# Vector engine's layer loop: spread matrices built two chunks ahead across ring halves and iterations, PSUM results consumed in pairs of chunks

A Trainium2 kernel in raw Bass, reviewed for correctness before it was run.

## The reference

~~~python
import numpy as np
import jax
import jax.numpy as jnp
def _softmax(x, axis=-1):
    return jax.nn.softmax(x, axis=axis)
def _gelu(x):
    return jax.nn.gelu(x, approximate=True)
def _silu(x):
    return jax.nn.silu(x)
def _sigmoid(x):
    return jax.nn.sigmoid(x)
def _layernorm(x, axis=-1, eps=1e-05):
    m = jnp.mean(x, axis=axis, keepdims=True)
    v = jnp.var(x, axis=axis, keepdims=True)
    return (x - m) / jnp.sqrt(v + eps)
def _scatter_add(tgt, idx, src, axis=0):
    return tgt.at[idx].add(src)
def _segment_sum(src, seg, n):
    return jax.ops.segment_sum(src, seg, n)
kernel_name = 'mk_rec_standalone_d1_rec_r8_f56a24'
def setup_inputs(seed: int=0):
    np.random.seed(seed)
    _w = jnp.asarray
    def _rec_inputs():
        import jax
        import jax.numpy as jnp
        _rk = jax.random.key(seed)
        r_users = jax.random.randint(jax.random.fold_in(_rk, 1), (1024,), 19, 49991, jnp.int32)
        return r_users
    r_users = _rec_inputs()
    def _L0_rec_setup():
        import jax, jax.numpy as jnp
        import numpy as np
        NUM_USERS = 6250
        NUM_ITEMS = 12500
        N_NODES = NUM_USERS + NUM_ITEMS
        NNZ = 250000
        LATENT = 64
        MINI = 16
        N_LAYERS = 3
        BATCH = 1024
        def _propagate(all_emb, rows, cols, vals):
            acc = all_emb
            x = all_emb
            for _ in range(N_LAYERS):
                x = jax.ops.segment_sum(vals[:, None] * x[cols], rows, num_segments=N_NODES)
                acc = acc + x
            return acc / (N_LAYERS + 1)
        def _upsample_nearest(x):
            idx = jnp.arange(LATENT) * MINI // LATENT
            return x[:, idx]
        key = jax.random.key(seed)
        ks = jax.random.split(key, 10)
        return {'emb_user': 0.1 * jax.random.normal(ks[0], (NUM_USERS, LATENT), jnp.float32), 'emb_item': 0.1 * jax.random.normal(ks[1], (NUM_ITEMS, LATENT), jnp.float32), 'bias_user': jnp.zeros((NUM_USERS, 1), jnp.float32), 'bias_item': jnp.zeros((NUM_ITEMS, 1), jnp.float32), 'mm_emb_user': 0.1 * jax.random.normal(ks[2], (NUM_USERS, MINI), jnp.float32), 'mm_emb_item': 0.1 * jax.random.normal(ks[3], (NUM_ITEMS, MINI), jnp.float32), 'graph_vals': jax.random.uniform(ks[4], (NNZ,), jnp.float32) / 32.0, 'users': jax.random.randint(ks[5], (BATCH,), 0, NUM_USERS, jnp.int32), 'graph_rows': jax.random.randint(ks[6], (NNZ,), 0, N_NODES, jnp.int32), 'graph_cols': jax.random.randint(ks[7], (NNZ,), 0, N_NODES, jnp.int32)}
    _L0_rec_all = _L0_rec_setup()
    _L0_rec_in = {k: v for k, v in _L0_rec_all.items() if k in ('emb_user', 'emb_item', 'bias_user', 'bias_item', 'mm_emb_user', 'mm_emb_item', 'graph_vals', 'graph_rows', 'graph_cols')}
    del _L0_rec_all
    return {'r_users': r_users, 'L0_rec_emb_user': _L0_rec_in['emb_user'], 'L0_rec_emb_item': _L0_rec_in['emb_item'], 'L0_rec_bias_user': _L0_rec_in['bias_user'], 'L0_rec_bias_item': _L0_rec_in['bias_item'], 'L0_rec_mm_emb_user': _L0_rec_in['mm_emb_user'], 'L0_rec_mm_emb_item': _L0_rec_in['mm_emb_item'], 'L0_rec_graph_vals': _L0_rec_in['graph_vals'], 'L0_rec_graph_rows': _L0_rec_in['graph_rows'], 'L0_rec_graph_cols': _L0_rec_in['graph_cols']}
def reference(r_users, L0_rec_emb_user, L0_rec_emb_item, L0_rec_bias_user, L0_rec_bias_item, L0_rec_mm_emb_user, L0_rec_mm_emb_item, L0_rec_graph_vals, L0_rec_graph_rows, L0_rec_graph_cols):
    import jax
    import jax.numpy as jnp
    def _L0_rec_ref(emb_user, emb_item, bias_user, bias_item, mm_emb_user, mm_emb_item, graph_vals, users, graph_rows, graph_cols):
        import jax, jax.numpy as jnp
        import numpy as np
        NUM_USERS = 6250
        NUM_ITEMS = 12500
        N_NODES = NUM_USERS + NUM_ITEMS
        NNZ = 250000
        LATENT = 64
        MINI = 16
        N_LAYERS = 3
        BATCH = 1024
        def _propagate(all_emb, rows, cols, vals):
            acc = all_emb
            x = all_emb
            for _ in range(N_LAYERS):
                x = jax.ops.segment_sum(vals[:, None] * x[cols], rows, num_segments=N_NODES)
                acc = acc + x
            return acc / (N_LAYERS + 1)
        def _upsample_nearest(x):
            idx = jnp.arange(LATENT) * MINI // LATENT
            return x[:, idx]
        all_emb = jnp.concatenate([emb_user, emb_item], axis=0)
        light_out = _propagate(all_emb, graph_rows, graph_cols, graph_vals)
        all_users, all_items = (light_out[:NUM_USERS], light_out[NUM_USERS:])
        mm_all = jnp.concatenate([mm_emb_user, mm_emb_item], axis=0)
        mm_out = _propagate(mm_all, graph_rows, graph_cols, graph_vals)
        mm_users, mm_items = (mm_out[:NUM_USERS], mm_out[NUM_USERS:])
        users_emb = all_users[users] + _upsample_nearest(mm_users[users])
        items_emb = all_items + _upsample_nearest(mm_items)
        rating = users_emb @ items_emb.T
        rating = rating + bias_user[users] + bias_item.T
        return jax.nn.sigmoid(rating)
    y = _L0_rec_ref(L0_rec_emb_user, L0_rec_emb_item, L0_rec_bias_user, L0_rec_bias_item, L0_rec_mm_emb_user, L0_rec_mm_emb_item, L0_rec_graph_vals, r_users, L0_rec_graph_rows, L0_rec_graph_cols)
    return y
_drawn_inputs = setup_inputs
def setup_inputs(seed=0):
    import zlib
    import numpy as np
    out = dict(_drawn_inputs(seed))
    spreads = {'L0_rec_bias_user': (0.0, 0.44), 'L0_rec_bias_item': (0.0, 0.1)}
    factors = {'L0_rec_emb_user': 8.0,
     'L0_rec_emb_item': 8.0,
     'L0_rec_mm_emb_user': 8.0,
     'L0_rec_mm_emb_item': 8.0,
     'L0_rec_graph_vals': 8.0}
    for name, (base, spread) in spreads.items():
        noise = np.random.default_rng([zlib.crc32(name.encode()), seed]).standard_normal(out[name].shape)
        drawn = base * np.exp(spread * noise) if base else spread * noise
        out[name] = jnp.asarray(drawn.astype(out[name].dtype))
    for name, factor in factors.items():
        out[name] = (out[name] * factor).astype(out[name].dtype)
    return out
~~~

## The kernel before

This version passed the check below.

~~~python
from contextlib import ExitStack
import concourse.bass as bass
from concourse import mybir
FP32 = mybir.dt.float32
BF16 = mybir.dt.bfloat16
I32 = mybir.dt.int32
ALU = mybir.AluOpType
ACT = mybir.ActivationFunctionType
AX = mybir.AxisListType
P = 128
USERS, ITEMS, F, MINI = 6250, 12500, 64, 16
NODES = USERS + ITEMS
NNZ = 250000
BATCH = 1024
LAYERS = 3
TILES = -(-NODES // P)
TABLE = TILES * P
ZERO_ROW = TABLE - 1
TW = TILES + TILES % 2
SG = 14
SORT_ITERS = -(-NNZ // (P * 2 * SG))
T = SORT_ITERS * 2 * SG
EDGES = T * P
LAST_E = NNZ - (P - 1) * T
UNITS = 2
UNIT = P // UNITS
LG = 8
RING = 2 * LG
K_LEAST = -(-(EDGES + TILES * (UNIT - 1)) // P)
LAYER_ITERS = -(-K_LEAST // RING)
K = LAYER_ITERS * RING
UCOLS = -(-K * UNITS // P)
R_SLOTS = 8
PS_SLOTS = 4
UTILES = -(-USERS // P)
U_LANES = USERS - (UTILES - 1) * P
I_FIRST = UTILES * P - USERS
I_TILES = (NODES // P) - UTILES
I_LAST = NODES - (NODES // P) * P
NB = 500
MT = BATCH // P
def build(nc, users, emb_u, emb_i, bias_u, bias_i, mm_u, mm_i, vals, rows, cols, out):
    table = nc.dram_tensor("table", [TABLE, F], FP32)
    slots = nc.dram_tensor("slots", [P * K, 4], I32)
    unit_map = nc.dram_tensor("unit_map", [P, UCOLS], I32)
    user_rows = nc.dram_tensor("user_rows", [P * UTILES, F], FP32)
    table_v = table.rearrange("(p t) f -> p (t f)", p=P)
    slots_v = slots.rearrange("(p k) w -> p (k w)", p=P)
    out_v = out.rearrange("(p m) n -> p m n", m=MT)
    with ExitStack() as ctx:
        def sb(name, shape, dt):
            return ctx.enter_context(nc.sbuf_tensor(name, shape, dt))
        def sem(name):
            return ctx.enter_context(nc.semaphore(name))
        arena = sb("arena", [P, ITEMS], FP32)
        payload = arena[:, 0:4 * T].rearrange("p (t w) -> p t w", w=4)
        payload_i = payload.bitcast(I32)
        rows_i = arena[:, 4 * T:5 * T].bitcast(I32)
        cols_i = arena[:, 5 * T:6 * T].bitcast(I32)
        resident = arena[:, 0:4 * (K + RING)].bitcast(I32).rearrange("p (k w) -> p k w", w=4)
        below = arena[:, 4 * (K + RING):ITEMS].bitcast(BF16)[:, 0:UCOLS * TILES].rearrange(
            "p (j t) -> p j t", t=TILES)
        items_t = arena[0:F + 1, :]
        rated = sb("rated", [P, MT, NB], FP32)
        flat = rated[:, :, :].rearrange("p m n -> p (m n)")
        vals_f = flat[:, 0:T]
        bits = flat[:, T:2 * T].bitcast(I32)
        new = sb("new", [P, TILES * F], FP32)
        total = sb("total", [P, TILES * F], FP32)
        new3 = new[:, :].rearrange("p (t f) -> p t f", f=F)
        mini = sb("mini", [P, TILES, MINI], FP32)
        fill_sb = sb("fill_sb", [P, K // RING, 4], I32)
        unit_off = sb("unit_off", [1, P * UCOLS], I32)
        gathered = sb("gathered", [P, RING, F], FP32)
        spread = sb("spread", [P, R_SLOTS, P], FP32)
        ring = sb("ring", [P, 2, LG, 4], I32)
        ring_f = ring[:, :, :, :].bitcast(FP32)
        pay = sb("pay", [P, 2, SG, 4], I32)
        pay_f = pay[:, :, :, :].bitcast(FP32)
        keys = sb("keys", [P, 2, SG], FP32)
        onehot = sb("onehot", [P, 2 * SG, TW], BF16)
        picked = sb("picked", [P, SG, TW], BF16)
        rank = sb("rank", [P, 2, SG], FP32)
        rank_i = sb("rank_i", [P, SG], I32)
        rank_lo = sb("rank_lo", [P, SG], I32)
        rank_hi = sb("rank_hi", [P, SG], I32)
        place = sb("place", [P, 2, SG], I32)
        iota_i = sb("iota_i", [P, TW], I32)
        lane_i = sb("lane_i", [P, 1], I32)
        lane_f = sb("lane_f", [P, 1], FP32)
        iota_t = sb("iota_t", [P, TW], BF16)
        iota_l = sb("iota_l", [P, P], FP32)
        ident = sb("ident", [P, P], FP32)
        ones = sb("ones", [P, P], BF16)
        earlier = sb("earlier", [P, P], BF16)
        not_earlier = sb("not_earlier", [P, P], BF16)
        zeros = sb("zeros", [P, TW], FP32)
        zeros_b = sb("zeros_b", [P, TW], BF16)
        ones_row = sb("ones_row", [1, P], FP32)
        filled = sb("filled", [P, TW], I32)
        units = sb("units", [P, TW], FP32)
        upto = sb("upto", [P, TW], FP32)
        base = sb("base", [P, 2, TW], FP32)
        unit_no = sb("unit_no", [P, UCOLS], I32)
        unit_tile = sb("unit_tile", [P, UCOLS], FP32)
        unit_word = sb("unit_word", [P, UCOLS], I32)
        who = sb("who", [P, MT], I32)
        who_f = sb("who_f", [P, 4, MT], FP32)
        who_i = sb("who_i", [P, 4, MT], I32)
        who_bias = sb("who_bias", [P, MT], FP32)
        who_emb = sb("who_emb", [P, MT, F], FP32)
        users_t = sb("users_t", [F + 1, MT, P], FP32)
        istage = sb("istage", [P, 2, 4 * F], FP32)
        psum = ctx.enter_context(nc.psum_tensor("psum", [P, 8, 512], FP32))
        counts = psum[:, 0, 0:TW]
        running = psum[:, 1, 0:2 * TW]
        s_const = sem("s_const")
        s_blank = sem("s_blank")
        s_rows = sem("s_rows")
        s_cols = sem("s_cols")
        s_vals = sem("s_vals")
        s_emb = sem("s_emb")
        s_mini = sem("s_mini")
        s_x0 = sem("s_x0")
        s_dve = sem("s_dve")
        s_ready = sem("s_ready")
        s_fill = sem("s_fill")
        s_filled = sem("s_filled")
        s_hot = sem("s_hot")
        s_key = sem("s_key")
        s_hotused = sem("s_hotused")
        s_base = sem("s_base")
        s_oh = sem("s_oh")
        s_ranked = sem("s_ranked")
        s_read = sem("s_read")
        s_copy = sem("s_copy")
        s_conv = sem("s_conv")
        s_place = sem("s_place")
        s_scat = [sem(f"s_scat{h}") for h in range(2)]
        s_pace = sem("s_pace")
        s_dvepace = sem("s_dvepace")
        s_uword = sem("s_uword")
        s_umap = sem("s_umap")
        s_uoff = sem("s_uoff")
        s_table = sem("s_table")
        s_tot = sem("s_tot")
        s_clean = sem("s_clean")
        s_head = sem("s_head")
        s_rest = sem("s_rest")
        s_pay = sem("s_pay")
        s_g = [sem(f"s_g{c}") for c in range(RING)]
        s_spread = sem("s_spread")
        s_chunk = sem("s_chunk")
        s_add = sem("s_add")
        s_who = sem("s_who")
        s_whoidx = sem("s_whoidx")
        s_whobias = sem("s_whobias")
        s_fin = sem("s_fin")
        s_urows = sem("s_urows")
        s_uemb = sem("s_uemb")
        s_ut = sem("s_ut")
        s_utc = sem("s_utc")
        s_stage = sem("s_stage")
        s_it = sem("s_it")
        s_itc = sem("s_itc")
        s_bias = sem("s_bias")
        s_rate = sem("s_rate")
        s_sig = sem("s_sig")
        s_out = [sem(f"s_out{m}") for m in range(MT)]
        block = ctx.enter_context(nc.Block())
        @block.sync
        def _(sp):
            sp.wait_ge(s_blank, 1)
            sp.dma_start(rows_i[0:P - 1, :], rows[0:(P - 1) * T].rearrange("(p t) -> p t", t=T)).then_inc(s_rows, 16)
            sp.dma_start(rows_i[P - 1:P, 0:LAST_E], rows[(P - 1) * T:NNZ].rearrange("(p t) -> p t", p=1)).then_inc(s_rows, 16)
            sp.wait_ge(s_blank, 2)
            sp.dma_start(cols_i[0:P - 1, :], cols[0:(P - 1) * T].rearrange("(p t) -> p t", t=T)).then_inc(s_cols, 16)
            sp.dma_start(cols_i[P - 1:P, 0:LAST_E], cols[(P - 1) * T:NNZ].rearrange("(p t) -> p t", p=1)).then_inc(s_cols, 16)
            sp.wait_ge(s_fill, 2)
            for n in range(RING):
                w = 4 * (K // RING)
                sp.dma_start(slots_v[:, n * w:(n + 1) * w], fill_sb[:, :, :].rearrange("p k w -> p (k w)")).then_inc(s_filled, 16)
            sp.wait_ge(s_blank, 4)
            for dst, ue, ie, s in ((new3, emb_u, emb_i, s_emb), (mini[:, :, :], mm_u, mm_i, s_mini)):
                sp.dma_start(dst[:, 0:UTILES - 1, :], ue[0:(UTILES - 1) * P, :].rearrange("(t p) f -> p t f", p=P)).then_inc(s, 16)
                sp.dma_start(dst[0:U_LANES, UTILES - 1, :], ue[(UTILES - 1) * P:USERS, :]).then_inc(s, 16)
                sp.dma_start(dst[U_LANES:P, UTILES - 1, :], ie[0:I_FIRST, :]).then_inc(s, 16)
                sp.dma_start(dst[:, UTILES:UTILES + I_TILES, :], ie[I_FIRST:I_FIRST + I_TILES * P, :].rearrange("(t p) f -> p t f", p=P)).then_inc(s, 16)
                sp.dma_start(dst[0:I_LAST, TILES - 1, :], ie[I_FIRST + I_TILES * P:ITEMS, :]).then_inc(s, 16)
            sp.wait_ge(s_x0, 1)
            sp.dma_start(table_v, new[:, :]).then_inc(s_table, 16)
            sp.wait_ge(s_uword, 1)
            sp.dma_start(unit_map[:, :], unit_word[:, :]).then_inc(s_umap, 16)
            sp.wait_ge(s_umap, 16)
            sp.dma_start(unit_off[0:1, :], unit_map.rearrange("(o p) j -> o (p j)", o=1)).then_inc(s_uoff, 16)
            for h in range(2):
                sp.wait_ge(s_scat[h], 16 * SG * SORT_ITERS)
            res = arena[:, 0:4 * (K + RING)].bitcast(I32)
            sp.dma_start(res[:, 0:4 * RING], slots_v[:, 0:4 * RING]).then_inc(s_head, 16)
            sp.dma_start(res[:, 4 * RING:4 * K], slots_v[:, 4 * RING:4 * K]).then_inc(s_rest, 16)
            sp.dma_start(res[:, 4 * K:4 * (K + RING)], slots_v[:, 0:4 * RING]).then_inc(s_rest, 16)
            with sp.Fori(1, LAYERS) as layer:
                sp.wait_ge(s_add, layer * (K * UNITS) + UNITS * PS_SLOTS)
                sp.dma_start(table_v, new[:, :]).then_inc(s_table, 16)
            sp.wait_ge(s_fin, 1)
            sp.dma_start(user_rows.rearrange("(p t) f -> p (t f)", p=P), total[:, 0:UTILES * F]).then_inc(s_urows, 16)
            sp.dma_start(items_t[F:F + 1, :], bias_i.rearrange("(o n) -> o n", o=1)).then_inc(s_bias, 16)
            with sp.Fori(0, ITEMS // NB) as j:
                for m in range(MT):
                    sp.wait_ge(s_sig, j * MT + (MT + m + 1))
                    sp.dma_start(out_v[:, m, bass.ds(j * NB, NB)], rated[:, m, :]).then_inc(s_out[m], 16)
            for m in range(MT):
                sp.wait_ge(s_out[m], 16 * (ITEMS // NB))
        @block.scalar
        def _(act):
            act.wait_ge(s_blank, 3)
            act.dma_start(vals_f[0:P - 1, :], vals[0:(P - 1) * T].rearrange("(p t) -> p t", t=T)).then_inc(s_vals, 16)
            act.dma_start(vals_f[P - 1:P, 0:LAST_E], vals[(P - 1) * T:NNZ].rearrange("(p t) -> p t", p=1)).then_inc(s_vals, 16)
            act.dma_start(who[:, :], users.rearrange("(p m) -> p m", m=MT)).then_inc(s_who, 16)
            act.wait_ge(s_fin, 1)
            for n in range(I_TILES // 4):
                if n >= 2:
                    act.wait_ge(s_it, n - 1)
                a = (UTILES + 4 * n) * F
                nc.scalar.activation(istage[:, n % 2, :], total[:, a:a + 4 * F], ACT.Copy).then_inc(s_stage, 1)
            act.wait_ge(s_whobias, 16 * MT)
            act.sem_inc(s_sig, MT)
            def rate(j, first):
                for m in range(MT):
                    act.wait_ge(s_rate, j * MT + (m + 1))
                    if not first:
                        act.wait_ge(s_out[m], j * 16)
                    nc.scalar.activation(rated[:, m, :], psum[:, m, 0:NB], ACT.Sigmoid,
                                         bias=who_bias[:, m:m + 1]).then_inc(s_sig, 1)
            rate(0, True)
            with act.Fori(1, ITEMS // NB) as j:
                rate(j, False)
        @block.gpsimd
        def _(pool):
            pool.iota(iota_i[:, :], pattern=[[1, TW]], base=0, channel_multiplier=0).then_inc(s_const, 1)
            pool.iota(lane_i[:, :], pattern=[[1, 1]], base=0, channel_multiplier=1).then_inc(s_const, 1)
            pool.iota(unit_no[:, :], pattern=[[1, UCOLS]], base=0, channel_multiplier=UCOLS).then_inc(s_const, 1)
            pool.memset(fill_sb[:, :, 1:4], 0).then_inc(s_fill, 1)
            pool.memset(fill_sb[:, :, 0:1], ZERO_ROW).then_inc(s_fill, 1)
            pool.wait_ge(s_emb, 16 * 5)
            pool.wait_ge(s_mini, 16 * 5)
            new4 = new[:, :].rearrange("p (t r) -> p t r", r=F // MINI)
            small = mini[:, :, :].rearrange("p t (f o) -> p (t f) o", o=1).broadcast_to([P, TILES * MINI, F // MINI])
            pool.tensor_tensor(new4, new4, small, ALU.add).then_inc(s_x0, 1)
            pool.wait_ge(s_filled, 16 * RING)
            with pool.Fori(0, SORT_ITERS) as i:
                for h in range(2):
                    pool.wait_ge(s_place, i * 2 + (h + 1))
                    pool.sem_inc(s_pace, 1)
                    for c in range(SG):
                        pool.indirect_dma_start(
                            out=slots[:, :], out_offset=bass.IndirectOffsetOnAxis(ap=place[:, h, c:c + 1], axis=0),
                            in_=pay[:, h, c, :], in_offset=None).then_inc(s_scat[h], 16)
            with pool.Fori(0, LAYERS) as layer:
                pool.wait_ge(s_table, layer * 16 + 16)
                pool.sem_inc(s_pace, 1)
                with pool.Fori(0, LAYER_ITERS) as i:
                    for h in range(2):
                        pool.wait_ge(s_pay, (layer * LAYER_ITERS + i) * 2 + (h + 1))
                        pool.sem_inc(s_pace, 1)
                        for c in range(LG):
                            pool.indirect_dma_start(
                                out=gathered[:, h * LG + c, :], out_offset=None, in_=table[:, :],
                                in_offset=bass.IndirectOffsetOnAxis(ap=ring[:, h, c, 0:1], axis=0)).then_inc(s_g[h * LG + c], 16)
            pool.wait_ge(s_whoidx, 1)
            for m in range(MT):
                pool.indirect_dma_start(
                    out=who_bias[:, m:m + 1], out_offset=None, in_=bias_u[:, :],
                    in_offset=bass.IndirectOffsetOnAxis(ap=who_i[:, 0, m:m + 1], axis=0)).then_inc(s_whobias, 16)
            pool.wait_ge(s_urows, 16)
            for m in range(MT):
                pool.indirect_dma_start(
                    out=who_emb[:, m, :], out_offset=None, in_=user_rows[:, :],
                    in_offset=bass.IndirectOffsetOnAxis(ap=who_i[:, 3, m:m + 1], axis=0)).then_inc(s_uemb, 16)
        @block.vector
        def _(dve):
            chain = [0]
            def link(ins):
                chain[0] += 1
                ins.then_inc(s_dve, 1)
                dve.wait_ge(s_dve, chain[0])
            nc.vector.memset(rows_i[96:P, LAST_E:T], ZERO_ROW).then_inc(s_blank, 1)
            nc.vector.memset(cols_i[96:P, LAST_E:T], ZERO_ROW).then_inc(s_blank, 1)
            nc.vector.memset(vals_f[96:P, LAST_E:T], 0.0).then_inc(s_blank, 1)
            nc.vector.memset(new3[:, TILES - 1, :], 0.0)
            nc.vector.memset(mini[:, TILES - 1, :], 0.0)
            link(nc.vector.memset(ones_row[:, :], 1.0))
            dve.sem_inc(s_blank, 1)
            nc.vector.memset(ones[:, :], 1.0)
            nc.vector.memset(zeros[:, :], 0.0)
            nc.vector.memset(zeros_b[:, :], 0.0)
            nc.vector.memset(users_t[F:F + 1, :, :], 1.0)
            dve.wait_ge(s_const, 3)
            nc.vector.tensor_copy(lane_f[:, :], lane_i[:, :])
            nc.vector.tensor_copy(iota_t[:, :], iota_i[:, :])
            link(nc.vector.tensor_copy(iota_l[:, :], iota_i[:, 0:P]))
            nc.vector.tensor_scalar(ident[:, :], iota_l[:, :], lane_f[:, 0:1], None, ALU.is_equal)
            nc.vector.tensor_scalar(earlier[:, :], iota_l[:, :], lane_f[:, 0:1], None, ALU.is_gt)
            nc.vector.tensor_scalar(not_earlier[:, :], iota_l[:, :], lane_f[:, 0:1], None, ALU.is_le).then_inc(s_ready, 1)
            dve.wait_ge(s_rows, 32)
            link(nc.vector.tensor_scalar(bits, rows_i, 7, None, ALU.logical_shift_right))
            link(nc.vector.tensor_copy(payload[:, :, 3], bits))
            def hot_group(i, h, first):
                if not first:
                    dve.wait_ge(s_hotused, i * 2 + (h - 1))
                nc.vector.tensor_copy(keys[:, h, :], payload[:, bass.ds(i * (2 * SG) + h * SG, SG), 3]).then_inc(s_key, 1)
                dve.wait_ge(s_key, i * 2 + (h + 1))
                for c in range(SG):
                    last = nc.vector.tensor_scalar(onehot[:, h * SG + c, :], iota_t[:, :], keys[:, h, c:c + 1],
                                                   None, ALU.is_equal)
                last.then_inc(s_hot, 1)
            for h in range(2):
                hot_group(0, h, True)
            with dve.Fori(1, SORT_ITERS) as i:
                for h in range(2):
                    hot_group(i, h, False)
            dve.wait_ge(s_vals, 32)
            nc.vector.tensor_copy(payload[:, :, 1], vals_f)
            link(nc.vector.tensor_scalar(bits, rows_i, P - 1, None, ALU.bitwise_and))
            link(nc.vector.tensor_copy(payload[:, :, 2], bits))
            dve.wait_ge(s_cols, 32)
            nc.vector.tensor_scalar(bits, cols_i, 7, None, ALU.logical_shift_right)
            link(nc.vector.tensor_scalar(rows_i, cols_i, P - 1, None, ALU.bitwise_and))
            link(nc.vector.scalar_tensor_tensor(payload_i[:, :, 0], rows_i, float(TILES), bits, ALU.mult, ALU.add))
            dve.wait_ge(s_hotused, 2 * SORT_ITERS)
            link(nc.vector.tensor_scalar(filled[:, :], counts, float(UNIT - 1), None, ALU.add))
            link(nc.vector.tensor_scalar(filled[:, :], filled[:, :], UNIT.bit_length() - 1, None, ALU.logical_shift_right))
            link(nc.vector.tensor_copy(units[:, :], filled[:, :]))
            link(nc.vector.tensor_tensor_scan(upto[:, :], units[:, :], zeros[:, :], 0.0, ALU.add, ALU.add))
            link(nc.vector.tensor_tensor(base[:, 0, :], upto[:, :], units[:, :], ALU.subtract))
            nc.vector.tensor_scalar(base[:, 1, :], base[:, 0, :], float(UNIT), None, ALU.mult)
            nc.vector.tensor_scalar(base[:, 0, :], base[:, 0, :], float(UNIT), None, ALU.mult).then_inc(s_base, 1)
            def hot(h, c):
                nc.vector.tensor_scalar(onehot[:, c, :], iota_t[:, :], pay_f[:, h, c, 3:4], None,
                                        ALU.is_equal)
                nc.vector.tensor_scalar(onehot[:, c + 1, :], iota_t[:, :], pay_f[:, h, c + 1, 3:4], None,
                                        ALU.is_equal).then_inc(s_oh, 1)
            def rank_group(i, h, first):
                if not first:
                    dve.wait_ge(s_scat[h], i * (16 * SG))
                nc.vector.tensor_copy(pay[:, h, :, :], payload_i[:, bass.ds(i * (2 * SG) + h * SG, SG), :]).then_inc(s_copy, 1)
                dve.wait_ge(s_copy, i * 2 + (h + 1))
                hot(h, 0)
                for c in range(0, SG, 2):
                    if c + 2 < SG:
                        hot(h, c + 2)
                    dve.wait_ge(s_ranked, i * SG + (h * SG + c) // 2 + 1)
                    for e in range(2):
                        last = nc.vector.tensor_tensor_reduce(
                            out=picked[:, c + e, :], in0=running[:, e * TW:(e + 1) * TW], in1=onehot[:, c + e, :], scale=1.0,
                            scalar=0.0, op0=ALU.mult, op1=ALU.add, accum_out=rank[:, h, c + e:c + e + 1])
                    last.then_inc(s_read, 1)
                dve.wait_ge(s_read, i * SG + (h + 1) * SG // 2)
                nc.vector.tensor_copy(rank_i[:, :], rank[:, h, :]).then_inc(s_conv, 1)
                dve.wait_ge(s_conv, (i * 2 + h) * 2 + 1)
                nc.vector.tensor_scalar(rank_lo[:, :], rank_i[:, :], P - 1, None, ALU.bitwise_and)
                nc.vector.tensor_scalar(rank_hi[:, :], rank_i[:, :], 7, None, ALU.logical_shift_right).then_inc(s_conv, 1)
                dve.wait_ge(s_conv, (i * 2 + h) * 2 + 2)
                nc.vector.scalar_tensor_tensor(place[:, h, :], rank_lo[:, :], float(K), rank_hi[:, :],
                                               ALU.mult, ALU.add).then_inc(s_place, 1)
            for h in range(2):
                rank_group(0, h, True)
            with dve.Fori(1, SORT_ITERS) as i:
                for h in range(2):
                    rank_group(i, h, False)
            n_b = unit_no[:, :].rearrange("p (j o) -> p j o", o=1).broadcast_to([P, UCOLS, TILES])
            u_b = upto[:, 0:TILES].rearrange("p (o t) -> p o t", o=1).broadcast_to([P, UCOLS, TILES])
            link(nc.vector.tensor_tensor(below, u_b, n_b, ALU.is_le))
            link(nc.vector.tensor_reduce(unit_tile[:, :], below, AX.X, ALU.add))
            nc.vector.tensor_scalar(unit_word[:, :], unit_tile[:, :], float(TILES - 1), float(F),
                                    ALU.min, ALU.mult).then_inc(s_uword, 1)
            dve.wait_ge(s_who, 16)
            link(nc.vector.tensor_copy(who_f[:, 0, :], who[:, :]))
            link(nc.vector.tensor_scalar(who_f[:, 1, :], who_f[:, 0, :], 0.0, float(USERS), ALU.is_lt, ALU.mult))
            link(nc.vector.tensor_tensor(who_f[:, 2, :], who_f[:, 0, :], who_f[:, 1, :], ALU.add))
            link(nc.vector.tensor_scalar(who_i[:, 0, :], who_f[:, 2, :], 0.0, float(USERS - 1), ALU.max, ALU.min))
            nc.vector.tensor_scalar(who_i[:, 1, :], who_i[:, 0, :], P - 1, None, ALU.bitwise_and)
            link(nc.vector.tensor_scalar(who_i[:, 2, :], who_i[:, 0, :], 7, None, ALU.logical_shift_right))
            nc.vector.scalar_tensor_tensor(who_i[:, 3, :], who_i[:, 1, :], float(UTILES), who_i[:, 2, :],
                                           ALU.mult, ALU.add).then_inc(s_whoidx, 1)
            dve.wait_ge(s_x0, 1)
            nc.vector.tensor_copy(total[:, :], new[:, :]).then_inc(s_tot, 1)
            dve.sem_inc(s_add, UNITS * PS_SLOTS)
            dve.wait_ge(s_head, 16)
            for h in range(2):
                nc.vector.tensor_copy(ring[:, h, :, :], resident[:, h * LG:(h + 1) * LG, :]).then_inc(s_pay, 1)
            dve.wait_ge(s_rest, 32)
            dve.wait_ge(s_uoff, 16)
            with dve.Fori(0, LAYERS) as layer:
                dve.wait_ge(s_table, layer * 16 + 16)
                dve.wait_ge(s_tot, layer + 1)
                nc.vector.memset(new[:, :], 0.0).then_inc(s_clean, 1)
                dve.wait_ge(s_clean, layer + 1)
                dve.sem_inc(s_dvepace, 1)
                with dve.Fori(0, LAYER_ITERS) as i:
                    done = (layer * LAYER_ITERS + i) * RING
                    def values(h, c):
                        n = h * LG + c
                        nc.vector.tensor_scalar(spread[:, n % R_SLOTS, :], iota_l[:, :], ring_f[:, h, c, 2:3],
                                                ring_f[:, h, c, 1:2], ALU.is_equal, ALU.mult).then_inc(s_spread, 1)
                    for h in range(2):
                        dve.wait_ge(s_pay, (layer * LAYER_ITERS + i) * 2 + (h + 1))
                        _, at = nc.values_load_multi_w_load_instructions(
                            unit_off[0:1, bass.ds(i * (RING * UNITS) + h * LG * UNITS, LG * UNITS)],
                            engines=(mybir.EngineType.DVE,), min_val=0, max_val=(TILES - 1) * F,
                            skip_runtime_bounds_check_because="the chip clamps each to (TILES - 1) * F above")
                        values(h, 0)
                        values(h, 1)
                        for c in range(LG):
                            n = h * LG + c
                            if c + 2 < LG:
                                values(h, c + 2)
                            dve.wait_ge(s_chunk, done + (n + 1))
                            for u in range(UNITS):
                                dve.wait_ge(s_add, done * UNITS + (UNITS * (PS_SLOTS + n) + u))
                                tile = new[:, bass.ds(at[c * UNITS + u], F)]
                                nc.vector.tensor_tensor(tile, tile, psum[:, (n % PS_SLOTS) * UNITS + u, 0:F],
                                                        ALU.add).then_inc(s_add, 1)
                        nc.vector.tensor_copy(ring[:, h, :, :], resident[:, bass.ds(i * RING + (RING + h * LG), LG), :]).then_inc(s_pay, 1)
                dve.wait_ge(s_add, (layer + 1) * (K * UNITS) + UNITS * PS_SLOTS)
                nc.vector.tensor_tensor(total[:, :], total[:, :], new[:, :], ALU.add).then_inc(s_tot, 1)
            dve.wait_ge(s_tot, LAYERS + 1)
            nc.vector.tensor_scalar(total[:, :], total[:, :], 1.0 / (LAYERS + 1), None, ALU.mult).then_inc(s_fin, 1)
            for n in range(I_TILES // 4):
                dve.wait_ge(s_it, n + 1)
                a = I_FIRST + 4 * P * n
                nc.vector.tensor_copy(items_t[0:F, a:a + 4 * P], psum[0:F, n % 2, :]).then_inc(s_itc, 1)
            dve.wait_ge(s_it, I_TILES // 4 + 1)
            nc.vector.tensor_copy(items_t[0:F, 0:I_FIRST], psum[0:F, 2, U_LANES:P])
            a = ITEMS - I_LAST - P
            nc.vector.tensor_copy(items_t[0:F, a:ITEMS], psum[0:F, 2, P:2 * P + I_LAST]).then_inc(s_itc, 1)
            for m in range(MT):
                dve.wait_ge(s_ut, m + 1)
                nc.vector.tensor_copy(users_t[0:F, m, :], psum[0:F, 3 + m % 2, 0:P]).then_inc(s_utc, 1)
        @block.tensor
        def _(pe):
            pe.wait_ge(s_ready, 1)
            pe.matmul(counts, ones[:, :], zeros_b[:, :], start=True, stop=True, skip_group_check=True)
            with pe.Fori(0, SORT_ITERS) as i:
                for h in range(2):
                    pe.wait_ge(s_hot, i * 2 + (h + 1))
                    for c in range(SG):
                        last = pe.matmul(counts, ones[:, :], onehot[:, h * SG + c, :], start=False, stop=True, skip_group_check=True)
                    last.then_inc(s_hotused, 1)
            pe.wait_ge(s_base, 1)
            pe.matmul(running, ones_row[:, :], base[0:1, :, :].rearrange("p a t -> p (a t)"), start=True, stop=True, skip_group_check=True)
            with pe.Fori(0, SORT_ITERS) as i:
                for h in range(2):
                    for c in range(0, SG, 2):
                        n = (h * SG + c) // 2 + 1
                        pair = onehot[:, c:c + 2, :].rearrange("p a t -> p (a t)")
                        pe.wait_ge(s_oh, i * SG + n)
                        pe.matmul(running, earlier[:, :], pair, start=False, stop=True, skip_group_check=True)
                        pe.matmul(running[:, TW:2 * TW], ones[:, :], onehot[:, c, :], start=False, stop=True, skip_group_check=True).then_inc(s_ranked, 1)
                        pe.wait_ge(s_read, i * SG + n)
                        pe.matmul(running, not_earlier[:, :], pair, start=False, stop=True, skip_group_check=True)
                        pe.matmul(running[:, 0:TW], ones[:, :], onehot[:, c + 1, :], start=False, stop=True, skip_group_check=True)
            with pe.Fori(0, LAYERS) as layer:
                with pe.Fori(0, LAYER_ITERS) as i:
                    done = (layer * LAYER_ITERS + i) * RING
                    for n in range(RING):
                        pe.wait_ge(s_spread, done + (n + 1))
                        pe.wait_ge(s_g[n], (layer * LAYER_ITERS + i) * 16 + 16)
                        pe.wait_ge(s_add, done * UNITS + UNITS * (n + 1))
                        for u in range(UNITS):
                            a, b = u * UNIT, (u + 1) * UNIT
                            last = pe.matmul(psum[:, (n % PS_SLOTS) * UNITS + u, 0:F], spread[a:b, n % R_SLOTS, :],
                                             gathered[a:b, n, :], start=True, stop=True)
                        last.then_inc(s_chunk, 1)
            pe.wait_ge(s_fin, 1)
            for n in range(I_TILES // 4):
                pe.wait_ge(s_stage, n + 1)
                if n >= 2:
                    pe.wait_ge(s_itc, n - 1)
                for q in range(4):
                    last = pe.transpose(psum[0:F, n % 2, q * P:(q + 1) * P], istage[:, n % 2, q * F:(q + 1) * F], ident[:, :])
                last.then_inc(s_it, 1)
            for q, t in enumerate((UTILES - 1, TILES - 2, TILES - 1)):
                last = pe.transpose(psum[0:F, 2, q * P:(q + 1) * P], total[:, t * F:(t + 1) * F], ident[:, :])
            last.then_inc(s_it, 1)
            pe.wait_ge(s_uemb, 16 * MT)
            for m in range(MT):
                if m >= 2:
                    pe.wait_ge(s_utc, m - 1)
                pe.transpose(psum[0:F, 3 + m % 2, 0:P], who_emb[:, m, :], ident[:, :]).then_inc(s_ut, 1)
            pe.wait_ge(s_itc, I_TILES // 4 + 1)
            pe.wait_ge(s_utc, MT)
            pe.wait_ge(s_bias, 16)
            with pe.Fori(0, ITEMS // NB) as j:
                for m in range(MT):
                    pe.wait_ge(s_sig, j * MT + (m + 1))
                    pe.matmul(psum[:, m, 0:NB], users_t[:, m, :], items_t[:, bass.ds(j * NB, NB)], start=True, stop=True).then_inc(s_rate, 1)
_INS = ["r_users", "L0_rec_emb_user", "L0_rec_emb_item", "L0_rec_bias_user", "L0_rec_bias_item",
        "L0_rec_mm_emb_user", "L0_rec_mm_emb_item", "L0_rec_graph_vals", "L0_rec_graph_rows",
        "L0_rec_graph_cols"]
def kernel(**inputs):
    import numpy as _np
    import concourse.bacc as _bacc
    from concourse import mybir as _mybir
    from concourse.bass_utils import run_bass_kernel_spmd as _run
    nc = _bacc.Bacc("TRN2", target_bir_lowering=False, num_devices=1)
    arrays, args = {}, []
    for name in _INS:
        a = _np.ascontiguousarray(inputs[name])
        if name == "L0_rec_bias_item":
            a = a.reshape(-1)
        arrays[name] = a
        args.append(nc.dram_tensor(name, a.shape, _mybir.dt.from_np(a.dtype), kind="ExternalInput").ap())
    args.append(nc.dram_tensor("out", (BATCH, ITEMS), _mybir.dt.float32, kind="ExternalOutput").ap())
    build(nc, *args)
    r = _run(nc, [arrays], core_ids=[0])
    return r.results[0]["out"]
~~~

## The change

The change removes a bubble from the propagation loop. The Vector engine used to restart its lookahead at every ring half, building the first two spread matrices only after the previous half had finished. Now chunks 0 and 1 are built once before the layers, and every step builds the next pair, crossing halves, iterations and layers. Results are taken from PSUM two chunks at a time, with one `s_chunk` wait in front of four adds.

~~~diff
--- before.py
+++ after.py
@@ -388,8 +388,15 @@
             dve.sem_inc(s_add, UNITS * PS_SLOTS)
             dve.wait_ge(s_head, 16)
             for h in range(2):
                 nc.vector.tensor_copy(ring[:, h, :, :], resident[:, h * LG:(h + 1) * LG, :]).then_inc(s_pay, 1)
+            def values(n):
+                h, c = n // LG % 2, n % LG
+                nc.vector.tensor_scalar(spread[:, n % R_SLOTS, :], iota_l[:, :], ring_f[:, h, c, 2:3],
+                                        ring_f[:, h, c, 1:2], ALU.is_equal, ALU.mult).then_inc(s_spread, 1)
+            dve.wait_ge(s_pay, 1)
+            values(0)
+            values(1)
             dve.wait_ge(s_rest, 32)
             dve.wait_ge(s_uoff, 16)
             with dve.Fori(0, LAYERS) as layer:
                 dve.wait_ge(s_table, layer * 16 + 16)
@@ -398,29 +405,23 @@
                 dve.wait_ge(s_clean, layer + 1)
                 dve.sem_inc(s_dvepace, 1)
                 with dve.Fori(0, LAYER_ITERS) as i:
                     done = (layer * LAYER_ITERS + i) * RING
-                    def values(h, c):
-                        n = h * LG + c
-                        nc.vector.tensor_scalar(spread[:, n % R_SLOTS, :], iota_l[:, :], ring_f[:, h, c, 2:3],
-                                                ring_f[:, h, c, 1:2], ALU.is_equal, ALU.mult).then_inc(s_spread, 1)
                     for h in range(2):
-                        dve.wait_ge(s_pay, (layer * LAYER_ITERS + i) * 2 + (h + 1))
+                        dve.wait_ge(s_pay, (layer * LAYER_ITERS + i) * 2 + (h + 2))
                         _, at = nc.values_load_multi_w_load_instructions(
                             unit_off[0:1, bass.ds(i * (RING * UNITS) + h * LG * UNITS, LG * UNITS)],
                             engines=(mybir.EngineType.DVE,), min_val=0, max_val=(TILES - 1) * F,
                             skip_runtime_bounds_check_because="the chip clamps each to (TILES - 1) * F above")
-                        values(h, 0)
-                        values(h, 1)
-                        for c in range(LG):
+                        for c in range(0, LG, 2):
                             n = h * LG + c
-                            if c + 2 < LG:
-                                values(h, c + 2)
-                            dve.wait_ge(s_chunk, done + (n + 1))
-                            for u in range(UNITS):
-                                dve.wait_ge(s_add, done * UNITS + (UNITS * (PS_SLOTS + n) + u))
-                                tile = new[:, bass.ds(at[c * UNITS + u], F)]
-                                nc.vector.tensor_tensor(tile, tile, psum[:, (n % PS_SLOTS) * UNITS + u, 0:F],
+                            values(n + 2)
+                            values(n + 3)
+                            dve.wait_ge(s_chunk, done + (n + 2))
+                            for k in range(2 * UNITS):
+                                dve.wait_ge(s_add, done * UNITS + (UNITS * (PS_SLOTS + n) + k))
+                                tile = new[:, bass.ds(at[c * UNITS + k], F)]
+                                nc.vector.tensor_tensor(tile, tile, psum[:, (n % PS_SLOTS) * UNITS + k, 0:F],
                                                         ALU.add).then_inc(s_add, 1)
                         nc.vector.tensor_copy(ring[:, h, :, :], resident[:, bass.ds(i * RING + (RING + h * LG), LG), :]).then_inc(s_pay, 1)
                 dve.wait_ge(s_add, (layer + 1) * (K * UNITS) + UNITS * PS_SLOTS)
                 nc.vector.tensor_tensor(total[:, :], total[:, :], new[:, :], ALU.add).then_inc(s_tot, 1)
~~~

## The check

The check is the build for the chip, then a run in the instruction-level simulator with its race detector on. The run must end, and the outputs must be finite and agree with the reference within bounds. The ways it can end:

A. it passes
B. a data race: two accesses to the same memory (SBUF, PSUM or DRAM) that nothing orders, a PSUM bank conflict among them
C. a semaphore race: a wait that different increments can meet, or an increment or clear that is not ordered with a wait and can change what the wait sees
D. deadlock or hang: instructions wait on each other for ever, whether the build finds the cycle, the simulator stops, or the run times out
E. NaN or inf turns up in an output or on the way
F. wrong values: finite, but they differ from the reference by more than the check allows
G. a read of memory that was never written or still holds another tile's data, or an access out of bounds
H. the build refuses the kernel: no space, an operand or instruction that the hardware rules do not allow, or a check of the builder such as low-precision accumulation
I. the chip stops the program with an error

## The review, before the run

Sizes: `LG` = 8, `RING` = 16, `R_SLOTS` = 8, `PS_SLOTS` = 4, `UNITS` = 2, K = 2048, `LAYER_ITERS` = 128. Write g = done + n for the global chunk number and I = layer * LAYER_ITERS + i.

**Ring read after refill (least trusted).** `values(n + 2)` now reaches into the other half. In half 0, n = 6 builds chunks 8 and 9 from ring half 1. In half 1, n = 14 builds 16 and 17, which map to half 0 through `n // LG % 2`.
- Two copies increment `s_pay` before the loop, and one more does at the end of each half. On entry to (I, h), 2 + 2I + h increments have been issued.
- The wait is now `* 2 + (h + 2)`, exactly that number, so every earlier refill has landed. The old `(h + 1)` would have left the cross-half read unordered.
- `values(16)` needs the refill from the end of half 0, increment 2I + 3, and half 1 waits for 2I + 3.
- Before the loop, `dve.wait_ge(s_pay, 1)` covers half 0, copied first by the same in-order engine.

**Ring overwrite.** Half 0 is refilled after n = 6 waits for `s_chunk` ≥ done + 8. PE reaches that only after `s_spread` for chunks 0–7 and `s_g[0..7]`, so the builds and the index-reading gathers are finished. Half 1 has the same cover at done + 16. Chunks 16 and 17 read the refilled half 0, which stays untouched until the next iteration's half 0 ends.

**Data across the wrap.** The refill for half 0 of the last iteration takes `resident[K : K + 8]`, a copy of slots 0–7. The lookahead into the next layer is therefore correct. After the last layer two surplus matrices go into spread slots 0 and 1, which nobody reads.

**spread slots.** `values(n + 2)` and `values(n + 3)` overwrite the slots of chunks g − 6 and g − 5. The previous pair waited for `s_chunk` ≥ g, so PE has read both. At n = 0 the previous iteration's wait for 16 chunks serves.

**s_spread.** Two increments come before the loop and sixteen in each iteration, in chunk order. Increment g + 1 belongs to chunk g, matching PE's `done + (n + 1)`.

**PSUM.** n is even, so bank `(n % PS_SLOTS) * UNITS + k` for k = 0..3 gives 0–3 or 4–7, and k = 2, 3 are chunk n + 1's banks. `at[c * UNITS + k]` selects the matching offsets. `s_chunk` ≥ g + 2 covers both chunks. PE rewrites these banks at chunk g + 4 only when `s_add` ≥ 2g + 10, after both adds of chunk g. PE writes to g + 2 and g + 3 meanwhile use the other four banks.

**s_add.** It starts at 8, and the wait before add k is 2g + 8 + k, all earlier adds. Overlapping dynamic tiles of `new` stay serialized, and the addition order, hence the numerics, is unchanged.

**Deadlock.** To finish g + 1, PE needs the add of chunk g − 3 (previous pair), its spread matrix (already built) and its gather. The gather for half h needs `s_pay` ≥ 2I + h + 1, met by the refill one iteration back. The vector engine's new `s_pay` waits depend only on its own earlier copies. No cycle.

**Earlier start of PE.** Chunks 0 and 1 of a layer may now run before `new` is cleared. They touch only PSUM, `spread` and `gathered`. The gathers still wait for `s_table`, which follows all adds of the previous layer. In layer 0, banks 0 and 1 held `counts` and `running`; PE passed `s_base` and every `s_read` first. The adds still follow the `s_clean` wait.

**Build.** `values` uses only static indices, the register-loaded list keeps its 16 entries, there are fewer register waits, and no memory is added. `s_rest` and `s_uoff` still precede the first use of the `resident` tail and `unit_off`.

Chances: A 94%, B 2%, C 1%, D 1%, E 0.3%, F 0.7%, G 0.3%, H 0.6%, I 0.1%.
Forecast: A.

## The result

The version passed the check.

## Why

No earlier try at this change and no run with a part left out is shown. The two runs shown are of the version before and of this version, and both passed. The reasons below come from the code. Write I = layer * LAYER_ITERS + i and g = done + n; K = 2048 and `LAYER_ITERS` = 128.

**Reading the other ring half.** In half 0 the step n = 6 builds chunks 8 and 9 from half 1. In half 1 the step n = 14 builds 16 and 17, which `n // LG % 2` maps back to half 0.
- Two `s_pay` increments precede the loop and each half adds one. At (I, h), 2I + h + 2 have been issued.
- `dve.wait_ge(s_pay, (layer * LAYER_ITERS + i) * 2 + (h + 2))` waits for all of them.
- The refill of half 1 that chunk 8 needs is increment 2I + 2; the refill of half 0 that chunk 16 needs is 2I + 3.
- The old `(h + 1)` falls one short in both cases. Other Vector instructions, some of them waited on, lie in between, so whether the check would have reported it is not run.

**Overwriting a ring half.** The refill follows the half's last `dve.wait_ge(s_chunk, done + (n + 2))`, which is done + 8 or done + 16. PE reaches those values only after the half's spread builds and gathers, so no reader of the old entries is left.

**Spread slots.** `values(n + 2)` and `values(n + 3)` replace chunks g − 6 and g − 5. The previous step waited for `s_chunk` ≥ g, so chunks up to g − 1 are finished. With that wait four slots would suffice; `R_SLOTS` is 8.

**Counting spreads.** Two increments before the loop and sixteen per iteration make 2 + 6144. PE's last wait is 6144. Without `values(0)` and `values(1)` in front, the first increment would belong to chunk 2, and PE would read slot 0 before anything was written there.

**PSUM pairs.** Because n is even, `(n % PS_SLOTS) * UNITS + k` gives banks 0–3 or 4–7. The wait for g + 2 covers both chunks. Had it stayed at `done + (n + 1)`, k = 2 and 3 would read chunk g + 1 with nothing ordering them after PE's writes. PE rewrites the banks of chunk g at chunk g + 4, when `s_add` ≥ 2g + 10, the value after both adds of g (8 + 2(g + 1)).

**Layer boundary.** The last refill of half 0 in a layer reads `resident` from column K, where `slots_v[:, 0:4 * RING]` was loaded again. The spreads built ahead are therefore those of the next layer's chunks 0 and 1. PE may run these chunks before `new` is cleared, but they write PSUM only, their gathers wait for `s_table`, and the adds come after `s_clean`.

**Progress.** PE at g + 1 needs `s_add` ≥ 2g + 4, the adds through chunk g − 3, which precede the Vector engine's wait for g + 2 in code order. The spread for g + 1 was built a step earlier. Its gather waits for a ring copy made one iteration back or before the loop, and for `s_table`, which needs no add of the layer it opens. No cycle results.

**Sums.** Adds still run in chunk order, each behind its own `s_add` wait, so the sums form in the same order as before.

The evidence does not settle whether the change is faster, nor how much margin the outputs have against the bounds.

## On a chip

A simulator pass leaves the speed of the new order on a chip open, and no chip run is shown. By the code, PE and VectorE stay on different PSUM banks in this loop because `s_chunk` counts finished chunks before the adds and the reuse waits count finished adds, which is what the Trainium skill's PSUM page asks for, since a collision there raises an error instead of stalling.

## The review in hindsight

The forecast was right. The deciding step was counting `s_pay`: 2 + 2I + h increments issued on entry against the new wait of the same number, together with naming the two steps that read the other ring half. The `s_chunk` ≥ g + 2 and `s_add` ≥ 2g + 10 counts closed the PSUM side.

Two statements were loose. The review says the old `(h + 1)` "would have left the cross-half read unordered". The count shows only that this semaphore would not cover the refill; adds on the same engine, each behind an `s_add` wait, stand between copy and read, and nothing run shows what the detector would say.

It also calls the add of chunk g − 3 part of the "previous pair". With g even the previous pair is g − 2 and g − 1, so g − 3 lies two pairs back. That makes the deadlock argument stronger, not weaker.

## What to carry to other kernels

When lookahead is extended across a buffer half or a loop trip, recount each semaphore from its pre-loop increments, and check that the wait covers the newest refill the lookahead reads, not only the half being consumed. When one wait is made to serve a pair of results, raise its value to the last result of the pair and recheck when the producer may rewrite the pair's banks. Follow the lookahead over the last trip too: the wrapped data must be there, and any surplus must land where nobody reads.
